# A change to a kernel

A Trainium2 kernel in Tile for eight cores. Each change is traced through the code before it is run; then its result is given, and at the end why.

## The inputs

From the reference program:

~~~python
kernel_name = 'mk_xattn_seq_d1_seqx_r4_61881b'
~~~

The reference program's inputs, by name, type and shape, before any split over the cores:

~~~text
x: bfloat16 [8, 512, 320]
ctx_2048: bfloat16 [8, 1601, 512]
fside_Bx4x4_0: bfloat16 [8, 4, 4]
L0_xattn_w_q: bfloat16 [320, 320]
L0_xattn_w_k: bfloat16 [512, 320]
L0_xattn_w_v: bfloat16 [512, 320]
L0_xattn_w_k_ip: bfloat16 [512, 320]
L0_xattn_w_v_ip: bfloat16 [512, 320]
L0_xattn_w_out: bfloat16 [320, 320]
L0_xattn_b_out: bfloat16 [320]
~~~

## The kernel

This version passes the check below. Parts that the changes do not touch are left out, as marked.

~~~python
import numpy as np
import concourse.bass as bass
import concourse.tile as tile
from concourse import mybir
from concourse.libnrt import get_dma_mask_from_physical, logical_to_physical_core_id
from concourse.libnrt import PhysicalAddress
from concourse.masks import make_identity
BF = mybir.dt.bfloat16
F32 = mybir.dt.float32
ALU = mybir.AluOpType
ACTF = mybir.ActivationFunctionType
AX = mybir.AxisListType
H, DH, D, C = 20, 16, 320, 512
NQ, NK, NIP = 512, 1593, 8
NT = 12
KPAD = 1664
# ... lines 17 to 20 left out
REST = 6
# ... lines 22 to 38 left out
def kernel(tc, ins, outs):
# ... lines 40 to 45 left out
    V, S, P, T = nc.vector, nc.scalar, nc.gpsimd, nc.tensor
    table = nc.inline_tensor(_constants(), name="consts_tab")
    from contextlib import ExitStack
    with ExitStack() as st:
        pool = st.enter_context(tc.tile_pool(name="keep", bufs=1))
        wpool = st.enter_context(tc.tile_pool(name="work", bufs=2))
# ... lines 52 to 54 left out
        ps_p = st.enter_context(tc.psum_pool(name="ps_p", bufs=2))
        PART = [(0, 0, 128), (1, 0, 128), (2, 0, 128), (3, 0, 64), (3, 64, 64)]
        every = [pool.tile([n, 7, D], BF, name=f"every{i}") for i, (_, _, n) in enumerate(PART)]
        rest = [pool.tile([128, D], BF, name=f"res{i}") for i in range(5)]
        res = [rest[i][lo:lo + n, :] for i, (_, lo, n) in enumerate(PART)]
        xi = pool.tile([128, D], BF, name="xi")
        cst = pool.tile([128, 32], F32, name="cst")
        ident = pool.tile([128, 128], BF, name="ident")
# ... lines 63 to 67 left out
        wk_s = pool.tile([128, 4, D], BF, name="wk_s")
        wv_s = pool.tile([128, 4, D], BF, name="wv_s")
        wki_s = pool.tile([128, 4, D], BF, name="wki_s")
        wvi_s = pool.tile([128, 4, D], BF, name="wvi_s")
        wo_s = pool.tile([128, 3, D], BF, name="wo_s")
        wo_p = pool.tile([128, 3, D], BF, name="wo_p")
        bo_s = pool.tile([128, D], BF, name="bo_s")
# ... lines 75 to 78 left out
        V.memset(ident[:], 0.0)
        make_identity(nc, ident[:], nomemset=True)
# ... lines 81 to 83 left out
        nc.sync.dma_start(out=wq_s[0:64, 2, 0:D], in_=wq[256:320, :])
# ... lines 85 to 96 left out
        xT = pool.tile([128, 3, NQ], BF, name="xT")
        QT = pool.tile([128, 3, NQ], BF, name="QT")
        QM = [pool.tile([128, 3, 2, 128], BF, name=f"QM{q}") for q in range(4)]
        cxT = pool.tile([128, 4, KPAD], BF, name="cxT")
        cipT = pool.tile([128, 4, NIP], BF, name="cipT")
        KT = pool.tile([128, 2, KPAD], BF, name="KT")
        KT2 = pool.tile([128, 3, 256], BF, name="KT2")
# ... lines 104 to 109 stand in the diff
        V.memset(warm[:], 0.0)
        every_out = out.rearrange("b (t p) d -> p t b d", p=128)
        with tc.manual_schedule(engines={mybir.EngineType.PE, mybir.EngineType.Activation, mybir.EngineType.DVE}):
            S.activation(out=warm[:], in_=warm[:], func=ACTF.Exp)
            P.tensor_copy(out=wq_s[:, 0:2, 320:384], in_=wq_s[:, 0:2, 256:320])
            P.tensor_copy(out=wq_s[0:64, 2, 320:384], in_=wq_s[0:64, 2, 256:320])
            P.memset(cxT[:, :, 1593:1600], 0.0)
            P.memset(cxT[:, :, 1657:1664], 0.0)
            P.memset(KP[:], 0.0)
            for t in range(13):
                P.memset(VA[:, t, :, :], 1.0)
            P.memset(wo_p[:], 0.0)
            wo_v = wo.rearrange("(u hh d) n -> u hh d n", u=5, hh=4)
            for hh in range(4):
                for k in range(2):
# ... lines 125 to 130 stand in the diff
            wt = wt3[:, 0, :]
            def heat(n):
                for _ in range(n):
                    T.matmul(wt, lhsT=zero[:, 0:128], rhs=zero[:], start=True, stop=True)
            def x_T(t, n, pt=None):
                if pt is None:
                    pt = ps_p.tile([128, 3, 2, 128], BF, name="pt", tag="pp")
                for k in range(n):
                    for c in range(3):
                        T.transpose(pt[0:TRI[c], c, k, :], xs[:, t + k, c * 128:c * 128 + TRI[c]], ident[:])
# ... lines 141 to 143 left out
            def ctx_T(t, early=False):
                pt = ps_p.tile([128, 2, 4, 128], BF, name="pt", tag="pp")
                if t == NT:
                    for c in range(4):
                        T.transpose(pt[:, 0, c, 0:65], cx(t)[0:65, c * 128:(c + 1) * 128], ident[0:65, 0:65])
# ... lines 149 to 152 left out
                for k in range(2):
                    if early and k:
                        pt = ps_p.tile([128, 2, 4, 128], BF, name="pt", tag="pp")
                    if t == 2 and k:
                        pt2, pt = pt, ps_p.tile([128, 2, 4, 128], BF, name="pt", tag="pp")
                    for c in range(4):
                        T.transpose(pt[:, k, c, :], cx(t + k)[:, c * 128:(c + 1) * 128], ident[:])
                    if early and k == 0:
                        S.activation(out=cxT[:, :, t * 128:(t + 1) * 128], in_=pt[:, 0], func=ACTF.Copy)
                    elif early:
# ... lines 163 to 166 left out
                elif not early:
                    V.tensor_copy(out=cxT[:, :, t * 128:(t + 2) * 128].rearrange("p c (t k) -> p t c k", t=2), in_=pt[:])
            def q_proj(g, lo, hi, pq=None):
                n, early = hi - lo, lo == 0 and g < 2
# ... lines 171 to 176 left out
                if early:
                    S.activation(out=QT[:, g, lo:hi], in_=pq[:, 0:n], func=ACTF.Copy)
                else:
                    V.tensor_copy(out=QT[:, g, lo:hi], in_=pq[:, 0:n])
            def masks(qb, g, src=None):
                if src is None:
                    src = QT[:, g, qb * 128:(qb + 1) * 128]
                for hb in range(2):
                    V.tensor_scalar(out=QM[qb][:, g, hb, :], in0=src,
                                    scalar1=cst[:, hb:hb + 1], scalar2=None, op0=ALU.mult)
            def k_proj(s, g, pk=None):
                lo, n, m = s * 256, 256 if s < REST else 128, 128 if g < 2 else 64
                if pk is None:
                    pk = ps_p.tile([128, 512], F32, name="pk", tag="pp")
                for c in range(4):
                    T.matmul(pk[0:m, 0:n], lhsT=wk_s[:, c, g * 128:g * 128 + m], rhs=cxT[:, c, lo:lo + n], start=c == 0, stop=c == 3)
                if g < 2:
                    V.tensor_copy(out=KT[:, g, lo:lo + n], in_=pk[:, 0:n])
                if s == REST:
                    for r in range(m // 32):
                        V.tensor_copy(out=KP[32 * r:32 * r + 32, g, 64 * (r % 2):64 * (r % 2) + 64], in_=pk[32 * r:32 * r + 32, 0:64])
            def k_pair(i):
                pk = ps_p.tile([128, 512], F32, name="pk", tag="pp")
                for c in range(4):
                    for o in range(2):
                        T.matmul(pk[64 * o:64 * o + 64, 0:256], lhsT=wk_s[:, c, 256:320], rhs=cxT[:, c, (4 * i + 2 * o) * 128:(4 * i + 2 * o + 2) * 128],
                                 start=c == 0, stop=c == 3, skip_group_check=True, tile_position=(0, 64 * o))
                V.tensor_copy(out=KT2[:, i, :], in_=pk[:, 0:256])
            def v_proj(t):
                pv = ps_p.tile([128, D], F32, name="pv", tag="pp")
                for c in range(4):
                    T.matmul(pv[:], lhsT=cxT[:, c, t * 128:(t + 1) * 128], rhs=wv_s[:, c, :], start=c == 0, stop=c == 3)
                V.tensor_copy(out=VA[:, t, :, 0:16], in_=pv[:].rearrange("p (h d) -> p h d", h=H))
                if t == NT:
                    va = VA[:, t, :, :].rearrange("p (u k b) d -> p u k b d", k=2, b=2)
                    for k in range(2):
                        V.tensor_scalar(out=va[:, :, k, :, :], in0=va[:, :, k, :, :],
# ... lines 214 to 231 stand in the diff
            banks = []
            for qb in range(4):
                banks += bank_list(qb)
            chunks = []
            k = 0
            while k < len(banks):
                n = 3
                chunks.append(list(range(k, min(k + n, len(banks)))))
                k += n
            where = {}
            def s_mm(ci, ch):
# ... lines 243 to 263 stand in the diff
                             func=ACTF.Exp, bias=SHIFT, scale=0.25)
                for i, b in enumerate(ch):
# ... lines 266 to 272 stand in the diff
                        if jj != j:
                            continue
                        pr, i, _ = where[b]
                        qb, g, r, t, *hf = banks[b][j]
                        for rr in ((r, r + 1) if t == NT else (r,)):
                            for hb in range(2):
                                head = 8 * g + 2 * (rr % 2 if g == 2 else rr) + hb
                                if hf:
                                    for k in range(2):
                                        todo.append((head, t + k, pr[:, i, 2 * j + k, 64 * hb:64 * hb + 64]))
                                elif h is None:
# ... lines 284 to 297 stand in the diff
                        seen.add(key)
            PI = pool.tile([128, 2, NQ], BF, name="PI")
            VWo = pool.tile([128, 2, D], BF, name="VWo")
            bdk = pool.tile([128, 3, 8, NIP], BF, name="bdk")
            bdv = pool.tile([128, 3, 8, NIP], BF, name="bdv")
            sip = pool.tile([128, 4, H, NIP], F32, name="sip")
            mx = pool.tile([128, 4, H], F32, name="mx")
            pn = pool.tile([128, 4, H, NIP], BF, name="pn")
            mk = pool.tile([128, 4, 8], F32, name="mk")
            def ip_kv(w, bd):
                if True:
                    pk = ps_p.tile([128, 3, NIP], F32, name="pki", tag="pp")
                    for g in range(3):
                        for c in range(4):
                            T.matmul(pk[0:TRI[g], g, :], lhsT=w[:, c, g * 128:g * 128 + TRI[g]], rhs=cipT[:, c, :],
# ... lines 313 to 323 left out
            def ip_mask(k):
                yb = cst[:, 13:17].unsqueeze(2).broadcast_to([128, 4, 4])
                if k == 0:
                    P.tensor_copy(out=bx[:], in_=bb_s[:].rearrange("p (m c) -> p m c", m=4))
                    V.tensor_scalar(out=bx[:, :, 0:3:2], in0=bx[:, :, 0:3:2], scalar1=31.0, scalar2=None, op0=ALU.mult)
                    V.tensor_scalar(out=bx[:, :, 1:4:2], in0=bx[:, :, 1:4:2], scalar1=15.0, scalar2=None, op0=ALU.mult)
                elif k == 1:
                    V.tensor_scalar(out=inx[:], in0=bx[:, :, 0], scalar1=cst[:, 12:13], scalar2=None, op0=ALU.is_le)
                    V.tensor_scalar(out=tmp[:], in0=bx[:, :, 2], scalar1=cst[:, 12:13], scalar2=None, op0=ALU.is_ge)
                    P.tensor_tensor(out=inx[:], in0=inx[:], in1=tmp[:], op=ALU.mult)
                elif k == 2:
# ... lines 335 to 337 left out
                    P.tensor_tensor(out=iny[:], in0=iny[:], in1=inx[:].unsqueeze(1).broadcast_to([128, 4, 4]), op=ALU.mult)
# ... lines 339 to 342 left out
            def ip_score(qb):
                pi = ps_p.tile([128, H, NIP], F32, name="pi", tag="pp")
                for g in range(3):
                    n = TRI[g]
                    T.matmul(pi[:, 8 * g:8 * g + n // 16, :].rearrange("p h j -> p (h j)"), lhsT=QT[0:n, g, qb * 128:(qb + 1) * 128],
# ... lines 348 to 350 left out
            def ip_max(qb):
                V.tensor_reduce(out=mx[:, qb, :], in_=sip[:, qb], axis=AX.X, op=ALU.max)
                P.tensor_tensor(out=sip[:, qb], in0=sip[:, qb], in1=mx[:, qb, :].unsqueeze(2).broadcast_to([128, H, NIP]), op=ALU.subtract)
            def ip_exp():
                S.activation(out=sip[:], in_=sip[:], func=ACTF.Exp)
            def ip_norm(qb):
                V.tensor_reduce(out=mx[:, qb, :], in_=sip[:, qb], axis=AX.X, op=ALU.add)
                V.reciprocal(out=mx[:, qb, :], in_=mx[:, qb, :])
                P.tensor_tensor(out=pn[:, qb], in0=sip[:, qb], in1=mx[:, qb, :].unsqueeze(2).broadcast_to([128, H, NIP]), op=ALU.mult)
            def ip_T(c, n):
                pt = ps_p.tile([128, 512], BF, name="pt", tag="pp")
                for qb in range(4):
                    T.transpose(pt[0:n, qb * 128:(qb + 1) * 128],
                                pn[:, qb, 16 * c:16 * c + n // 8, :].rearrange("p h j -> p (h j)"), ident[:])
                V.tensor_copy(out=PI[0:n, c, :], in_=pt[0:n, :])
            def ip_vwo(g):
                n = TRI[g]
                o, m = ((0, 64), (64, 64), (0, 32))[g]
                pw = ps_p.tile([128, D], F32, name="pw", tag="pp")
                T.matmul(pw[o:o + m, :], lhsT=bdv[0:n, g, 0:n // 16, :].rearrange("p h j -> p (h j)"), rhs=wo_s[0:n, g, :], start=True, stop=True)
                V.tensor_copy(out=VWo[o:o + m, g // 2, :], in_=pw[o:o + m, :])
            def xb_add():
                for t in range(4):
                    P.tensor_tensor(out=xb[:, t, :], in0=xs[:, t, :], in1=bo_s[:], op=ALU.add)
# ... lines 375 to 380 stand in the diff
            ones = pool.tile([128, 1], BF, name="ones")
            P.memset(ones[:], 1.0)
            P.memset(fmine[:], 1.0)
# ... lines 384 to 411 stand in the diff
                    pos[i] = ps_p.tile([128, D], F32, name="po", tag="pp")
                po = pos[i]
                qs = slice(qb * 128, qb * 128 + 128)
                if k < 2:
                    m = (128, 32)[k]
                    T.matmul(po[:], lhsT=PI[0:m, k, qs], rhs=VWo[0:m, k, :], start=k == 0, stop=i == 3 and k == 1)
                    if i == 3 and k == 1:
                        V.tensor_tensor(out=xi[:], in0=po[:], in1=xb[:, 3, :], op=ALU.add)
                else:
# ... lines 421 to 459 stand in the diff
                send(4)
            cst_ = ExitStack()
# ... lines 462 to 468 stand in the diff
                    pa = PhysicalAddress.from_phys(dst, node_id=0)
                    if r:
                        mask = get_dma_mask_from_physical(int(arm) % 128, dst)
                        cc.remote_dma(ev[:, r - 1, :], res[i], remote_sem=cc.sems[i], pid=pa.pnc, routing_id=pa.rid, dma_engine_mask=mask)
                    else:
                        if i == 0:
                            cc.wait_entry_barrier(synchronizes=[])
                        nsem = sum(get_dma_mask_from_physical(logical_to_physical_core_id(arm.logical + k, 0, trn_type="TRN2"),
                                                              int(arm) % 128).bit_count() for k in range(1, 8))
                        for j in store:
                            qb, lo, n = PART[j]
                            nc.sync.dma_start(out=every_out[lo:lo + n, qb, 0, :], in_=res[j])
                        for j in store:
                            qb, lo, n = PART[j]
                            cc.wait_inc(cc.sems[j], nsem, acquire=[every[j][:]])
                            nc.sync.dma_start(out=every_out[lo:lo + n, qb, 1:8, :], in_=every[j][:])
            jobs = {}
            def J(name, cols, dve, deps, fn, *a, pp=True, arr=0):
                jobs[name] = (cols, dve, deps.split(), pp, arr, fn, a)
            ARR = {2: 14200, 4: 15000, 6: 15800, 8: 16600, 10: 17400, 12: 17600}
            for t, arr in ARR.items():
                J(f"c{t}", 1024 if t < NT else 512, 598, "", ctx_T, t, arr=arr)
# ... lines 491 to 497 left out
            for t in range(13):
                J(f"v{t}", 1280, 430 if t < NT else 900, f"c{t // 2 * 2}", v_proj, t, arr=22000)
            J("x1", 384, 330, "", x_T, 1, 1, arr=21500)
            J("x2", 768, 600, "", x_T, 2, 2, arr=21500)
            for g in range(3):
                J(f"q{g}r", 384, 198, "x1", q_proj, g, 128, 256)
                J(f"q{g}s", 768, 331, "x2", q_proj, g, 256, 512)
                for qb in range(1, 4):
                    J(f"m{qb}{g}", 0, 330, f"q{g}r" if qb == 1 else f"q{g}s", masks, qb, g, pp=False)
            for k in range(4):
                J(f"ipm{k}", 0, 450 if k == 3 else 250, f"ipm{k - 1}" if k else "", ip_mask, k, pp=False, arr=40000)
            J("xb", 0, 0, "", xb_add, pp=False, arr=40000)
            J("ipk", 500, 405, "c12", ip_kv, wki_s, bdk, arr=26000)
            J("ipv", 500, 405, "c12", ip_kv, wvi_s, bdv, arr=27000)
            for qb in range(4):
                J(f"ips{qb}", 250, 235, "ipk ipm3 m02 " + ("q0s q1s q2s" if qb > 1 else "q0r q1r q2r"), ip_score, qb)
                J(f"ipx{qb}", 0, 250, f"ips{qb}", ip_max, qb, pp=False)
            for g in range(3):
                J(f"ipw{g}", 320, 398, "ipv", ip_vwo, g, arr=30000)
            J("ipe", 0, 0, "ipx0 ipx1 ipx2 ipx3", ip_exp, pp=False)
            for qb in range(4):
                J(f"ipn{qb}", 0, 500, "ipe", ip_norm, qb, pp=False)
            J("ipt0", 512, 331, "ipn0 ipn1 ipn2 ipn3", ip_T, 0, 128)
            J("ipt1", 512, 331, "ipn0 ipn1 ipn2 ipn3", ip_T, 1, 32)
            IP = "ipt0 ipt1 ipw0 ipw1 ipw2 xb"
# ... lines 523 to 528 left out
            k_proj(0, 0)
            pk1 = ps_s.tile([128, 3, 512], F32, name="pk1", tag="sc")
            q_proj(1, 0, 128)
            k_proj(0, 1, pk1[:, 0, :])
            def needs(b):
                r = set()
                for qb, g, _, t, *_ in banks[b]:
                    r.add(f"k{t // 4}p" if g == 2 and t < NT else f"k{t // 2}{g}")
# ... lines 537 to 559 stand in the diff
                    sl = banks[b][j]
                    n += (128 if sl[3] == NT else 64) // (2 if h is not None and len(sl) == 4 else 1)
                return n
            nch = len(chunks)
            SEM_PD, SEM_DP, SEM_AP, SEM_PA, SWITCH, EXP = 200, 100, 174, 200, 109, 1331
            GO, HOLD, SLOTS = 24, 24, 28
            ready = {"c0": 13300, "k00": 14550, "m00": 13800, "m01": 15100, "k01": 15400}
# ... lines 567 to 569 left out
            banks_pp = [14550.0, 15100.0]
            held = {}
            due = {n: 52.0 for n in jobs}
            for n in IP.split():
                due[n] = 56.0
            for k in range(nch):
                for b in chunks[k]:
                    for n in needs(b):
                        due[n] = min(due.get(n, 99), k)
            gdue = [min(b // 3 for b, _, _ in g[0]) + HOLD for g in groups]
            for k, (g, *_) in enumerate(groups):
                for b, j, _ in g:
                    n = f"v{banks[b][j][3]}"
                    due[n] = min(due[n], gdue[k] - 1)
            for _ in range(6):
                for n, job in jobs.items():
# ... lines 586 to 588 left out
            exp_end = []
            left = [0] * nch
            for g in groups:
                for b, _, _ in g[0]:
                    left[b // 3] += 1
            INF = 1e12
            def cyc(t):
                k = int(t // TICK)
                if tick.get(k - 1, 0) < 3060 and t > 17066:
                    return 1 / 1.2
                return 1 / 1.95
            def s_cols(ch):
                n = {}
                for b in ch:
                    for qb, g, r, t, *_ in banks[b]:
                        n[t == NT, r] = n.get((t == NT, r), 0) + 256
# ... lines 605 to 607 left out
            def pe(mode, cols, start, weight):
                t = max(clock["t"], start) + (SWITCH if mode != clock["mode"] else 0)
                end = t + cols * cyc(t)
                k = int(t // TICK)
                tick[k] = tick.get(k, 0) + weight
                clock["t"], clock["mode"] = end, mode
                return end
            def dve(cost, start):
                clock["dve"] = max(clock["dve"], start) + cost
                return clock["dve"]
            def freed():
                return sum(1 for c in range(len(exp_end)) if left[c] == 0)
            def cx_held():
                n = 0
                for i in range(7):
                    n += f"c{2 * i}" not in ready
                return n
            def pp_time():
                return min(banks_pp)
            def pp_take(until):
                i = banks_pp.index(min(banks_pp))
# ... lines 629 to 644 stand in the diff
                    sdur = sc * cyc(now) + SWITCH
                    limit = max(rs, (exp_end[c - 1] if c else 0) - SEM_PA - sdur) + 60
                    if rs <= now:
                        s_mm(c, chunks[c])
                        end = pe("S", sc, rs, sw)
                        exp_end.append(max(exp_end[-1] if c else 0, end + SEM_PA) + EXP * len(chunks[c]) / 3)
                        continue
                else:
                    rs, limit = INF, INF
                t0 = (exp_end[-1] if c else now + EXP) - EXP * c
                sw_f = SWITCH if clock["mode"] != "F" else 0
                sw_a = SWITCH if clock["mode"] != "A" else 0
                cand = []
                for name, job in jobs.items():
                    if all(d in ready for d in job[2]):
                        e = max([now, job[4]] + [ready[d] + SEM_DP for d in job[2]])
                        if job[3]:
                            e = max(e, pp_time() + SEM_DP)
# ... lines 663 to 684 stand in the diff
                    go = ngrp or c - freed() + cx_held() >= GO
                    if go and max(cs) < c and all(v in ready for v in vs):
                        e = max([now] + [exp_end[k] + SEM_AP for k in cs] + [ready[v] + SEM_DP for v in vs])
                        if first:
                            e = max(e, pp_time() + SEM_DP)
                        cand.append((e, "av", None, acols * cyc(now) + sw_a, gdue[ngrp]))
                cand.sort(key=lambda x: x[4])
                late = lambda x: t0 + EXP * x[4] - now - x[3] < URGENT
                pick = None
                for x in cand:
                    if x[0] <= now + 20 and (now + x[3] <= limit or late(x)):
                        pick = x
                        break
                if pick is None:
                    nxt = [x[0] for x in cand if x[0] > now and (x[0] + x[3] <= limit or late(x))] + [rs]
                    if min(nxt) >= INF:
                        nxt = [x[0] for x in cand]
                        assert nxt, (c, ngrp, list(jobs)[:2], clock, banks_pp)
                    t = max(min(nxt), now + 1)
                    clock["t"] = t
                    continue
                _, kind, item, _, _ = pick
                if kind == "job":
                    name = item
                    cols, dc, deps, pp, arr, fn, a = jobs.pop(item)
                    fn(*a)
                    end = pe("F", cols, now, cols) if cols else now
                    if name == "ipe":
                        exp_end[-1] += 627
                        ready[name] = exp_end[-1]
                        continue
                    fin = dve(dc, end + SEM_PD) if dc else end
                    if pp:
                        pp_take(fin)
                    if name.startswith("ipm") or name.startswith("ipx") or name.startswith("ipn"):
# ... lines 720 to 765 stand in the diff
        cst_.close()
        fmin = wpool.tile([1, 1], F32, name="fmin")
        V.tensor_reduce(out=fmin[:], in_=fall[:].rearrange("p r f -> p (r f)"), axis=AX.X, op=ALU.min)
        V.tensor_scalar(out=fbad[:], in0=fmin[:], scalar1=0.5, scalar2=None, op0=ALU.is_lt)
        bad = nc.values_load(fbad[0:1, 0:1], min_val=0, max_val=1, skip_runtime_bounds_check_because="a comparison gives 0 or 1")
        pst.close()
        with tc.If(bad > 0, preferred_fallthrough_block=False), ExitStack() as sst:
            fkeep = sst.enter_context(tc.tile_pool(name="slow1", bufs=1))
            fpool = sst.enter_context(tc.tile_pool(name="slow", bufs=2))
            rall = fkeep.tile([128, 4, D], BF, name="rall")
# ... lines 776 to 778 left out
            for u in range(5):
                if u < 4:
                    V.tensor_copy(out=KU[:, u, :], in_=KT[:, u // 2, 0:NK])
# ... lines 782 to 784 left out
            for t in range(0, NT, 2):
                o = 64 * (t // 2 % 2)
                V.tensor_copy(out=KU[0:64, 4, t * 128:(t + 2) * 128], in_=KT2[o:o + 64, t // 4, :])
            for r in range(2):
                V.tensor_copy(out=KU[32 * r:32 * r + 32, 4, 1536:NK], in_=KP[32 * r:32 * r + 32, 2, 64 * r:64 * r + 57])
            with tc.For_i(0, 4, 1) as qi:
# ... lines 791 to 846 left out
                po = ps_p.tile([128, D], F32, name="pq2", tag="pp")
# ... lines 848 to 855 left out
            with tc.collective(replica_groups=[list(range(8))], shared_outs=[allr[:]], sems=1) as c2:
                for qb in range(4):
                    c2.remote_dma_broadcast_einops(allr[:, :, qb, :], rall[:, qb, :], remote_sem=c2.sems[0], repeat="R p f -> S p R f")
                c2.wait_inc(c2.sems[0], 64, acquire=[allr[:]])
            nc.sync.dma_start(out=out.rearrange("b (t p) d -> p b t d", p=128), in_=allr[:])
~~~

## The check

Each version is built for the chip and then run in the instruction-level simulator with its race detector on. The run must end, and the outputs must be finite and agree with the reference within bounds. A version can fail by a data race, a semaphore race, a deadlock, NaN or inf, wrong values, a read of memory that it has not written, or a refusal by the build. The simulator fills memory that was never written with NaN and refuses most reads of bytes that still belong to an earlier tile. Tile gives a tile its slot at its first write; tiles of one tag take their slots in the order in which the code first writes them, while other ready work may be reordered; a deadlock over slots is found when the kernel is built. The race detector takes semaphore waits and drains, with what follows from them, as order. Queue order serves between TensorE's matmuls and transposes, except in the row-tile case below; on another engine it does not order a compute instruction's write after an earlier compute instruction's read, whatever the distance. It also counts as data races, when nothing orders them, two engines on one PSUM bank and 32-partition quadrant, reads included; two matmuls from different row tiles of one tiling mode into one bank and quadrant; and two Pool instructions in which different Q7 cores both read or both write the same 16 partitions, the cores being counted from each operand's start partition. A wait on an engine's compute instruction covers its earlier compute instructions. Most reads of SBUF or PSUM bytes last written under another tensor's name are refused, padding included.

## Change 1, to the kernel above

~~~diff
--- before.py
+++ after.py
@@ -104,6 +104,7 @@
         KP = pool.tile([128, 3, 128], BF, name="KP")
         VA = pool.tile([128, 13, H, 32], BF, name="VA")
         xb = pool.tile([128, 4, D], F32, name="xb")
+        onh = [pool.tile([128, 3, 2, 32], BF, name=f"onh{k}") for k in range(2)]
         on2 = [pool.tile([128, 3, 4, 32], BF, name=f"on{k}") for k in range(2)]
         warm = pool.tile([128, 1], F32, name="warm")
         V.memset(zero[:], 0.0)
@@ -125,6 +126,7 @@
                     (nc.sync if (hh, k) == (3, 1) else P).dma_start(out=wo_p[32 * hh + 16 * k:32 * hh + 16 * k + 16, 0:3 - k, :], in_=wo_v[k::2, hh].rearrange("u d n -> d u n"))
             for k in range(2):
                 P.memset(on2[k][:], 0.0)
+                P.memset(onh[k][:], 0.0)
             nc.sync.dma_start(out=bo_s[:], in_=bo.rearrange("(o d) -> o d", o=1).broadcast_to([128, D]))
             nc.sync.dma_start(out=bb_s[:], in_=bbox[0].rearrange("(o m) c -> o (m c)", o=1).broadcast_to([128, 16]))
             wt3 = ps_s.tile([128, 3, 512], F32, name="wt", tag="sc")
@@ -214,18 +216,27 @@
                                         scalar1=cst[:, 17 + k:18 + k], scalar2=None, op0=ALU.mult)
             def bank_list(qb):
                 r = []
+                rest = [[(qb, 0, 0, NT), (qb, 1, 0, NT)], [(qb, 0, 2, NT), (qb, 1, 2, NT)]]
+                if qb == 3:
+                    r += rest
+                    for h in range(2):
+                        for s in range(0, 6, 2):
+                            for g in range(2):
+                                for k in range(4):
+                                    r.append([(qb, g, k, 2 * s, h), (qb, g, k, 2 * s + 2, h)])
+                        for t in (0, 4, 8):
+                            for k in range(2):
+                                r.append([(qb, 2, k, t, h), (qb, 2, 2 + k, t + 2, h)])
+                    return r
                 for s in range(6):
                     for g in range(2):
                         for k in range(4):
                             r.append([(qb, g, k, 2 * s), (qb, g, k, 2 * s + 1)])
-                r += [[(qb, 0, 0, NT), (qb, 1, 0, NT)], [(qb, 0, 2, NT), (qb, 1, 2, NT)]]
-                for t in range(0, 12, 4) if qb < 3 else (8,):
+                r += rest
+                for t in range(0, 12, 4):
                     for k in range(4):
                         o = t + 2 * (k // 2)
                         r.append([(qb, 2, k, o), (qb, 2, k, o + 1)])
-                for h in range(2 if qb == 3 else 0):
-                    for k in range(4):
-                        r.append([(qb, 2, k, 2 * (k // 2), h), (qb, 2, k, 4 + 2 * (k // 2), h)])
                 if qb % 2 == 0:
                     r.append([(qb, 2, 0, NT), (qb + 1, 2, 0, NT)])
                 return r
@@ -243,21 +254,19 @@
                 n = len(ch)
                 ps = ps_s.tile([128, 3, 2, 256], F32, name="sc", tag="sc")
                 pr = ppool.tile([128, 3, 4, 128], BF, name="pr", tag="pr")
-                order = [(banks[b][j][3] < NT, j, i) for j in range(2) for i, b in enumerate(ch)]
-                for _, j, i in sorted(order):
-                    for qb, g, r, t, *hf in [banks[ch[i]][j]]:
-                        if hf:
-                            rows, h = slice(32 * r, 32 * r + 32), hf[0]
-                            for k in range(2):
-                                T.matmul(ps[:, i, j, 128 * k:128 * k + 128].rearrange("p (h q) -> p h q", h=2), lhsT=KT2[rows, t // 4, 128 * k:128 * k + 128],
-                                         rhs=QM[qb][rows, g, :, 64 * h:64 * h + 64], start=True, stop=True, tile_position=(rows.start, 0))
-                            continue
-                        if t == NT:
-                            rows = slice(32 * r, 32 * r + 64)
-                            lhsT = KP[rows, g, :]
-                        else:
-                            rows = slice(32 * r, 32 * r + 32)
-                            lhsT = KT[rows, g, t * 128:(t + 1) * 128] if g < 2 else KT2[rows, t // 4, t % 2 * 128:t % 2 * 128 + 128]
+                order = [(banks[b][j][3] < NT, j, k, i) for i, b in enumerate(ch) for j in range(2) for k in range(len(banks[b][j]) - 3)]
+                for _, j, k, i in sorted(order):
+                    qb, g, r, t, *hf = banks[ch[i]][j]
+                    rows = slice(32 * r, 32 * r + (64 if t == NT else 32))
+                    t += k
+                    if t == NT:
+                        lhsT = KP[rows, g, :]
+                    else:
+                        lhsT = KT[rows, g, t * 128:(t + 1) * 128] if g < 2 else KT2[rows, t // 4, t % 2 * 128:t % 2 * 128 + 128]
+                    if hf:
+                        T.matmul(ps[:, i, j, 128 * k:128 * k + 128].rearrange("p (h q) -> p h q", h=2), lhsT=lhsT,
+                                 rhs=QM[qb][rows, g, :, 64 * hf[0]:64 * hf[0] + 64], start=True, stop=True, tile_position=(rows.start, 0))
+                    else:
                         T.matmul(ps[:, i, j, :], lhsT=lhsT, rhs=QM[qb][rows, g, :, :].rearrange("p h q -> p (h q)"), start=True, stop=True,
                                  tile_position=(rows.start, 0))
                 S.activation(out=pr[:, 0:n, :, :].rearrange("p n h q -> p n (h q)"), in_=ps[:, 0:n, :, :].rearrange("p n j q -> p n (j q)"),
@@ -266,7 +275,7 @@
                     where[b] = (pr, i, ci)
             acc = {}
             seen = set()
-            def av(bs, kind):
+            def av(bs, un, kind):
                 for j in range(2):
                     todo = []
                     for b, jj, h in bs:
@@ -284,14 +293,13 @@
                                     todo.append((head, t, pr[:, i, 2 * j + hb, :]))
                                 else:
                                     todo.append((head, t, pr[:, i, 2 * j + hb, 64 * h:64 * h + 64]))
-                    if todo and len(todo[0][2].shape) and any(len(banks[b][0]) == 5 for b, _, _ in bs):
-                        todo.sort(key=lambda x: x[1] % 2)
+                    todo.sort(key=lambda x: x[1] % 2)
                     for head, t, rhs in todo:
                         u, hh = head // 4, head % 4
-                        ka = (qb, min(kind, 2))
+                        ka = (un, kind)
                         if ka not in acc:
-                            acc[ka] = ps_p.tile([128, (4, 1, 2)[ka[1]], 128 if kind < 2 else 64], F32, name="acc", tag="pp")
-                        a, col = acc[ka], kind - 2 if kind > 1 else u % 4
+                            acc[ka] = ps_p.tile([128, 1 if kind else 4, 128 if un < 3 else 64], F32, name="acc", tag="pp")
+                        a, col = acc[ka], u % 4
                         key = (*ka, hh)
                         T.matmul(a[32 * hh:32 * hh + 32, col, :], lhsT=VA[:, t, head, :], rhs=rhs,
                                  start=key not in seen, stop=True, skip_group_check=True, tile_position=(0, 32 * hh))
@@ -375,6 +383,7 @@
             oTs = {}
             us = {}
             lall = pool.tile([128, 4, 20], F32, name="lall")
+            lflat = lall[:].rearrange("p a h -> p (a h)")
             fmine = pool.tile([1, 16], F32, name="fmine")
             fall = pool.tile([1, 8, 16], F32, name="fall")
             fbad = pool.tile([1, 1], mybir.dt.int32, name="fbad")
@@ -384,28 +393,24 @@
             pos = {}
             def normalize(on, u, rl):
                 V.tensor_tensor(out=on, in0=u[:, :, :, 0:16], in1=rl.broadcast_to(list(u.shape[:3]) + [16]), op=ALU.mult)
-            def fin_a(qb, last):
-                if qb not in us:
-                    us[qb] = wpool.tile([128, 5, 4, 32], F32, name="u")
-                    oTs[qb] = wpool.tile([128, 3, 128], BF, name="oT")
-                u, oT, on = us[qb], oTs[qb], on2[qb % 2]
+            def fin_a(un, last):
+                a = 4 if un < 3 else 2
+                if un not in us:
+                    ut = wpool.tile([128, 640], F32, name="u")
+                    us[un] = ut[:, 0:160 * a].rearrange("p (u a d) -> p u a d", u=5, a=a)
+                    oTt = wpool.tile([128, 384], BF, name="oT")
+                    oTs[un] = oTt[:, 0:96 * a].rearrange("p (u q) -> p u q", u=3)
+                u, oT, on = us[un], oTs[un], on2[un % 2] if un < 3 else onh[un - 3]
                 lo, hi = (4, 5) if last else (0, 4)
-                V.transpose(u[:, lo:hi, :, :].rearrange("p u a d -> p (u a d)"), acc[qb, last][:].rearrange("p u q -> p (u q)"))
+                V.transpose(u[:, lo:hi, :, :].rearrange("p u a d -> p (u a d)"), acc[un, last][:].rearrange("p u q -> p (u q)"))
                 rl = wpool.tile([128, 5, 4, 1], F32, name="rl")
-                V.reciprocal(out=rl[:, lo:hi], in_=u[:, lo:hi, :, 16:17])
+                V.reciprocal(out=rl[:, lo:hi, 0:a], in_=u[:, lo:hi, :, 16:17])
                 for k in range(1 if last else 2):
-                    normalize(on[:, lo // 2:(hi + 1) // 2, :, 16 * k:16 * k + 16], u[:, lo + k:hi:2], rl[:, lo + k:hi:2])
-                V.tensor_copy(out=lall[:, qb, lo * 4:hi * 4], in_=u[:, lo:hi, :, 16])
+                    normalize(on[:, lo // 2:(hi + 1) // 2, :, 16 * k:16 * k + 16], u[:, lo + k:hi:2], rl[:, lo + k:hi:2, 0:a])
+                first = un * 20 if un < 4 else 70
+                V.tensor_copy(out=lflat[:, first + lo * a:first + hi * a], in_=u[:, lo:hi, :, 16])
                 lo, hi = (2, 3) if last else (0, 2)
                 V.transpose(oT[:, lo:hi, :].rearrange("p u q -> p (u q)"), on[:, lo:hi].rearrange("p u a d -> p (u a d)"))
-            def fin_half(h):
-                u, oT, on = us[3], oTs[3], on2[1]
-                a = slice(2 * h, 2 * h + 2)
-                V.transpose(u[:, 4, a, :].rearrange("p a d -> p (a d)"), acc[3, 2][:, h, :])
-                rl = wpool.tile([128, 5, 4, 1], F32, name="rl")
-                V.reciprocal(out=rl[:, 4:5, a], in_=u[:, 4:5, a, 16:17])
-                normalize(on[:, 2:3, a, 0:16], u[:, 4:5, a, :], rl[:, 4:5, a])
-                V.transpose(oT[:, 2, 64 * h:64 * h + 64], on[:, 2, a, :].rearrange("p a d -> p (a d)"))
             def fin_step(i, k):
                 qb = PART[i][0]
                 if k == 0:
@@ -421,39 +426,40 @@
                     T.matmul(po[:], lhsT=oTs[qb][:, k - 2, :], rhs=wo_p[:, k - 2, :], start=False, stop=k == 4)
                 if k == 4:
                     V.tensor_tensor(out=res[i], in0=po[:], in1=xb[:, qb, :], op=ALU.add)
-            def out_start():
-                po = pos["tail"] = ps_p.tile([128, D], F32, name="po", tag="pp")
-                T.matmul(po[:], lhsT=ident[:], rhs=xi[:], start=True, stop=False)
-                for u in range(2):
-                    T.matmul(po[:], lhsT=oTs[3][:, u, :], rhs=wo_p[:, u, :], start=False, stop=u == 1)
-            def out_half(h):
+            def half_step(h, k):
                 o = slice(64 * h, 64 * h + 64)
-                po = pos["tail"][o, :]
-                T.matmul(po, lhsT=oTs[3][:, 2, o], rhs=wo_p[:, 2, :], start=False, stop=True, skip_group_check=True, tile_position=(0, 64 * h))
-                S.activation(out=res[3 + h], in_=po, func=ACTF.Copy)
+                if k == 0:
+                    pos["half", h] = ps_p.tile([128, D], F32, name="po", tag="pp")
+                po = pos["half", h][o, :]
+                lhsT, rhs = (oTs[3 + h][:, k - 1, :], wo_p[:, k - 1, :]) if k else (ident[:, o], xi[:])
+                T.matmul(po, lhsT=lhsT, rhs=rhs, start=k == 0, stop=k == 3, tile_position=(0, 64 * h))
+                if k == 3:
+                    if h:
+                        S.activation(out=res[3 + h], in_=po, func=ACTF.Copy)
+                    else:
+                        V.tensor_copy(out=res[3 + h], in_=po)
             oks = [pool.tile([128, 1], F32, name=f"ok{k}") for k in range(2)]
             def check(src, k):
                 n = src.shape[1]
-                cl = wpool.tile([128, 76], F32, name="cl")
+                cl = wpool.tile([128, 78], F32, name="cl")
                 V.tensor_scalar(out=cl[:, 0:n], in0=src, scalar1=LOW, scalar2=HIGH, op0=ALU.max, op1=ALU.min)
                 V.tensor_tensor(out=cl[:, 0:n], in0=cl[:, 0:n], in1=src, op=ALU.is_equal)
                 V.tensor_reduce(out=oks[k][:], in_=cl[:, 0:n], axis=AX.X, op=ALU.min)
-            lflat = lall[:].rearrange("p a h -> p (a h)")
             def fin_last():
-                u, oT, on, a = us[3], oTs[3], on2[1], slice(2, 4)
+                u, oT, on = us[4], oTs[4], onh[1]
                 lv = u[:, 4, :, 16]
                 rl = wpool.tile([128, 1, 2, 1], F32, name="rl2")
-                cl = wpool.tile([128, 4], F32, name="cl2")
+                cl = wpool.tile([128, 2], F32, name="cl2")
                 okb = wpool.tile([128, 1], BF, name="okb")
-                V.transpose(u[:, 4, a, :].rearrange("p a d -> p (a d)"), acc[3, 2][:, 1, :])
-                V.reciprocal(out=rl[:], in_=u[:, 4:5, a, 16:17])
+                V.transpose(u[:, 4, :, :].rearrange("p a d -> p (a d)"), acc[4, 1][:, 0, :])
+                V.reciprocal(out=rl[:], in_=u[:, 4:5, :, 16:17])
                 V.tensor_scalar(out=cl[:], in0=lv, scalar1=LOW, scalar2=HIGH, op0=ALU.max, op1=ALU.min)
-                normalize(on[:, 2:3, a, 0:16], u[:, 4:5, a, :], rl[:])
+                normalize(on[:, 2:3, :, 0:16], u[:, 4:5, :, :], rl[:])
                 V.tensor_tensor(out=cl[:], in0=cl[:], in1=lv, op=ALU.is_equal)
-                V.transpose(oT[:, 2, 64:128], on[:, 2, a, :].rearrange("p a d -> p (a d)"))
+                V.transpose(oT[:, 2, :], on[:, 2, :, :].rearrange("p a d -> p (a d)"))
                 V.tensor_reduce(out=oks[1][:], in_=cl[:], axis=AX.X, op=ALU.min)
                 V.tensor_tensor(out=okb[:], in0=oks[0][:], in1=oks[1][:], op=ALU.mult)
-                out_half(1)
+                half_step(1, 3)
                 pc = ps_p.tile([1, 1], F32, name="pc", tag="pp")
                 T.matmul(pc[:], lhsT=okb[:], rhs=ones[:], start=True, stop=True)
                 V.tensor_scalar(out=fmine[:, 0:1], in0=pc[:], scalar1=127.5, scalar2=None, op0=ALU.is_ge)
@@ -462,7 +468,7 @@
             cc = cst_.enter_context(tc.collective(replica_groups=[list(range(8))], shared_outs=[e[:] for e in every] + [fall[:]], sems=6))
             def send(i):
                 ev = every[i]
-                store = {3: [], 4: [3, 4]}.get(i, [i])
+                store = [i]
                 for arm in tc.SwitchCoreId([mybir.EngineType.Pool] + [mybir.EngineType.SP] * bool(store), n=128):
                     r = arm.logical % 8
                     dst = logical_to_physical_core_id(arm.logical - r, 0, trn_type="TRN2")
@@ -537,23 +543,17 @@
                     r.add(f"m{qb}{g}")
                 return r
             groups = []
-            for qb in range(4):
-                own = [(b, [j for j in range(2) if banks[b][j][0] == qb]) for b in range(len(banks))]
+            pairs = lambda lst: [lst[k:k + 2] for k in range(0, len(lst), 2)]
+            for un in range(5):
+                qb, h = (un, None) if un < 3 else (3, un - 3)
+                own = [(b, [(b, j, h) for j in range(2) if banks[b][j][0] == qb and banks[b][j][4:] in ((), (h,))]) for b in range(len(banks))]
                 own = [x for x in own if x[1]]
-                g2 = [x for x in own if banks[x[0]][0][1] == 2]
-                main = [x for x in own if x not in g2]
-                def flat(lst, h=None):
-                    return [(b, j, h) for b, js in lst for j in js if h is None or len(banks[b][j]) == 4 or banks[b][j][4] == h]
-                cut = lambda lst: [lst[k:k + 2] for k in range(0, len(lst), 2)]
-                if qb < 3:
-                    part = [(flat(p), 0) for p in cut(main)] + [(flat(p), 1) for p in cut(g2)]
-                else:
-                    part = [(flat(p), 0) for p in cut(main)]
-                    part += [(flat(p, h), 2 + h) for p in [g2[:1]] + [g2[1:3], g2[3:5], g2[5:6], g2[6:8], g2[8:9], g2[9:11], g2[11:12], g2[12:]] for h in range(2)]
-                    part = [p for p in part if p[0]]
-                ks = [k for _, k in part]
-                for k, (p, kind) in enumerate(part):
-                    groups.append((p, qb, kind, kind not in ks[:k], kind not in ks[k + 1:]))
+                for kind in range(2):
+                    sel = [x for x in own if (banks[x[0]][0][1] == 2) == kind]
+                    last = [x for x in sel if x[0] in chunks[-1]] if un == 4 else []
+                    part = [[y for _, z in p for y in z] for p in pairs(sel[:len(sel) - len(last)]) + [[x] for x in last]]
+                    for k, p in enumerate(part):
+                        groups.append((p, un, kind, k == 0, k == len(part) - 1))
             def a_cols(g):
                 n = 0
                 for b, j, h in g:
@@ -629,16 +629,15 @@
                 banks_pp[i] = until
                 return i
             ngrp = 0
-            outs_left = [0, 1, 2, 3]
             URGENT = 0
-            steps = [0] * 4
-            TOTAL = [5, 5, 5, 2]
+            steps = [0] * 6
+            TOTAL = [5, 5, 5, 2, 4, 3]
             half = {}
-            last_a = max(k for k, g in enumerate(groups) if g[2] == 2)
-            while len(exp_end) < nch - 1 or ngrp < last_a or jobs or steps != TOTAL:
+            last_a = min(k for k, g in enumerate(groups) if any(b in chunks[-1] for b, _, _ in g[0]))
+            while len(exp_end) < nch or ngrp < last_a or jobs or steps != TOTAL:
                 now = clock["t"]
                 c = len(exp_end)
-                s_ok = c < nch - 1 and all(n in ready for b in chunks[c] for n in needs(b)) and c - freed() + cx_held() < SLOTS
+                s_ok = c < nch and all(n in ready for b in chunks[c] for n in needs(b)) and c - freed() + cx_held() < SLOTS
                 if s_ok:
                     rs = max([ready[n] + SEM_DP for b in chunks[c] for n in needs(b)] + ([exp_end[c - 2] + SEM_AP] if c > 1 else []))
                     sc, sw = s_cols(chunks[c])
@@ -663,22 +662,25 @@
                         if name == "ipe" and e > now:
                             continue
                         cand.append((e, "job", name, job[0] * cyc(now) + (sw_f if job[0] else 0), due[name]))
-                for i in range(4):
-                    k, qb = steps[i], PART[i][0]
+                for i in range(6):
+                    k = steps[i]
                     if k == TOTAL[i]:
                         continue
-                    if k < 2:
-                        ok = (("fb", qb) in held if i < 3 else c >= nch - 16) and all(n in ready for n in IP.split())
-                        e = max([now] + ([pp_time() + SEM_DP] if k == 0 else []) + [ready.get(n, 0) + SEM_DP for n in IP.split()])
+                    e = max([now] + ([pp_time() + SEM_DP] if k == 0 else []))
+                    if i < 4 and k < 2:
+                        ok = (("fb", i) in held or i == 3 and c >= nch - 34) and all(n in ready for n in IP.split())
+                        e = max([e] + [ready.get(n, 0) + SEM_DP for n in IP.split()])
                     else:
-                        key = ("fb" if i < 3 else "fa", qb)
-                        ok = key in held and (i < 3 or c == nch)
-                        e = max(now, held.get(key, 0) + SEM_DP, exp_end[-2] + SEM_AP if i == 3 else 0)
+                        key = ("fa", 4) if i == 5 else ("fb", i - (i > 3))
+                        ok = key in held and steps[3] == 2
+                        if i < 3:
+                            ok = key in held
+                        e = max(e, held.get(key, 0) + SEM_DP)
                     if ok:
                         cand.append((e, "out", i, 320 * cyc(now) + sw_f, c))
                     break
                 if ngrp < last_a:
-                    g, qb, kind, first, end = groups[ngrp]
+                    g, un, kind, first, end = groups[ngrp]
                     cs = [b // 3 for b, _, _ in g]
                     vs = {f"v{banks[b][j][3]}" for b, j, _ in g}
                     acols = a_cols(g)
@@ -720,46 +722,40 @@
                         fin += 600
                     ready[name] = fin
                 elif kind == "av":
-                    g, qb, kind, first, end = groups[ngrp]
+                    g, un, kind, first, end = groups[ngrp]
                     ngrp += 1
                     if first:
-                        held["acc", qb, kind] = pp_take(INF)
+                        held["acc", un, kind] = pp_take(INF)
                     cols = a_cols(g)
                     fin = pe("A", cols, now, cols)
                     for b, _, _ in g:
                         left[b // 3] -= 1
-                    av(g, kind)
+                    av(g, un, kind)
                     if end:
                         start = max(clock["dve"], fin + SEM_PD)
-                        fin_a(qb, kind)
-                        banks_pp[held["acc", qb, kind]] = start + (598, 198, 140)[kind]
-                        held["fb" if kind else "fa", qb] = dve((1900, 1000, 850)[kind], fin + SEM_PD)
+                        fin_a(un, kind)
+                        w = 1 if un < 3 else 2
+                        banks_pp[held["acc", un, kind]] = start + (598, 198)[kind] / w
+                        held["fb" if kind else "fa", un] = dve((1900, 1000)[kind] / w + 100, fin + SEM_PD)
+                        if (un, kind) == (4, 0):
+                            check(lflat[:, 0:78], 0)
+                            dve(600, 0)
                 else:
                     k = steps[item]
                     steps[item] += 1
-                    fin_step(item, k)
+                    if item < 4:
+                        fin_step(item, k)
+                    else:
+                        half_step(item - 4, k)
                     end = pe("F", 320, now, 320)
                     if k == 0:
                         half[item] = pp_take(INF)
-                    if item == 3 and k == 1:
+                    if k == TOTAL[item] - 1 and item != 5:
                         banks_pp[half[item]] = dve(402, end + SEM_PD)
-                    if k == 4:
-                        t = dve(402, end + SEM_PD)
-                        banks_pp[half[item]] = t
-                        send(item)
-            early = [g for g in groups[last_a:] if all(b not in chunks[-1] for b, _, _ in g[0])]
-            final = groups[last_a + len(early):]
-            av(*early[0][:3:2])
-            fin_half(0)
-            check(lflat[:, 0:76], 0)
-            s_mm(nch - 1, chunks[-1])
-            out_start()
-            for g in early[1:]:
-                av(*g[:3:2])
-            out_half(0)
-            send(3)
-            for g in final:
-                av(*g[:3:2])
+                        if item != 3:
+                            send(min(item, 3))
+            for g in groups[last_a:]:
+                av(*g[:3])
             fin_last()
         cc.remote_dma_broadcast_einops(fall[:], fmine[:], remote_sem=cc.sems[5], repeat="R p f -> S p R f")
         cc.wait_inc(cc.sems[5], 16, acquire=[fall[:]])
~~~

### Trace

1. The hunks, in order.
 - Buffers: new SBUF `onh`, two `[128,3,2,32]` BF tiles, 384 B per partition each, zeroed by Pool.
 - `bank_list`: for `qb == 3` every non-NT bank becomes half-query (five-tuples with `h`), two K tiles per slot `j`; g=2 banks now pair `(qb,2,k,t,h)` with `(qb,2,2+k,t+2,h)`.
 - `s_mm`: new order key and operand choice; PSUM tag "sc".
 - `av`: keyed by `un` (0..4); `acc` shapes, tag "pp".
 - `lflat` moves up. `fin_a` takes `un`, with views of `u`, `oT`; `fin_half` goes.
 - `half_step` replaces `out_start`/`out_half`. `check` width becomes 78. `fin_last` uses `onh[1]`.
 - `send`: `store = [i]`.
 - `groups`, `steps`, `TOTAL`, `last_a`, the tail of the scheduling loop.

2. Bank counts. For qb 0 to 2: 48 + 2 + 12 = 62, plus one NT pair for qb 0 and 2, so 63, 62, 63. For qb 3: 2 + 2·(24 + 6) = 62. The total is 250, so `nch` = 84 and the last chunk holds only bank 249. Banks 188 and 189 are `rest`, 190–213 are h=0 with g 0/1, 214–219 are h=0 with g=2, 220–243 and 244–249 the same for h=1. The old qb 3 count was 48 + 2 + 4 + 8 = 62, so the totals agree.

3. Which PSUM bank does a score matmul write? `ps = ps_s.tile([128, 3, 2, 256], F32, ...)`: one `i` spans 2·256·4 = 2048 B, exactly one PSUM bank, and `j` chooses its half. So both slots of one entry in `banks` land in one bank, over all 128 partitions (all four quadrants), since lhsT has 128 columns.

4. Which row tiles write it? `rows = slice(32 * r, 32 * r + (64 if t == NT else 32))` and `tile_position=(rows.start, 0)`.
 - First trip, bank 0: `(0,0,0,0)` and `(0,0,0,1)`, r = 0 for both. One row tile.
 - Full-query g=2: `(qb,2,k,o)` and `(qb,2,k,o+1)`, equal r. One row tile.
 - NT banks: `(qb,0,0,NT)`, `(qb,1,0,NT)`, r = 0 for both; then 2 and 2; the cross-qb bank is 0 and 0.
 - qb 3, g 0/1: `(qb, g, k, 2 * s, h), (qb, g, k, 2 * s + 2, h)`, equal r.
 - qb 3, g=2: `r.append([(qb, 2, k, t, h), (qb, 2, 2 + k, t + 2, h)])`. Bank 214 has r = 0 in j=0 and r = 2 in j=1; bank 249 has r = 1 and r = 3. These are different row tiles.
 The removed line paired `(qb, 2, k, 2 * (k // 2), h)` with `(qb, 2, k, 4 + 2 * (k // 2), h)`, one r for both slots.

5. Is r = 2+k the right place for the data? `k_pair` writes tiles 4i, 4i+1 to rows 0–63 and 4i+2, 4i+3 to rows 64–127. For t+2, KT2 rows from 64 are needed, so r = 2, 3 is correct in value. The choice is arithmetically sound; the concern is only the shared bank.

6. Does anything order the two row tiles? Chunk 72 is banks 216, 217, 218. Its order is `sorted` on (flag, j, k, i): six matmuls with j=0, then six with j=1. For i=0 (bank 216: `(3,2,0,4,0)`, `(3,2,2,6,0)`) the j=0 matmuls use tile (32·0, 0) and write columns 0–127 and 128–255 of the first half; three to six queue places later the j=1 matmuls use tile (64, 0) and write the second half of the same bank. All are 32-row, 128-column tiles, one tiling mode. No `wait`, drain or other engine stands between them; the Exp activation reads only after all twelve. Disjoint columns do not help, because the conflict goes by bank and quadrant.

7. Could queue order serve? The Trainium skill's PSUM page says that different row tiles cannot access one PSUM bank at the same time, that software must synchronise them, and that two such writes into one bank and quadrant raised the collision error. Its TensorE page says matmuls from different row groups run concurrently. Tile gives two TensorE instructions queue order only, which it states is insufficient across row tiles. The check's detector counts exactly this pair. No dependency on data exists either: the j=1 operands are KT2 and QM[3], ready long before, so no semaphore wait on the j=0 result arises. The conflict occurs in all twelve g=2 banks of qb 3, on every schedule.

8. Could something end the run earlier? Space first: `onh` adds 768 B per partition. `u` stays at 640 fp32 and `oT` at 384 bf16; `cl` grows by 8 B while `cl2` shrinks.

9. Is `lflat` whole when read? un 0–2 write 0–59; un 3 starts at 60 with a=2: kind 0 fills 60–67, kind 1 68–69. un 4 starts at 70: kind 0 fills 70–77. `check(lflat[:, 0:78], 0)` is emitted after `fin_a(4, 0)`, hence after all of these. The last two sums are tested in `fin_last` from `u[:, 4, :, 16]`.

10. Does `av` see every V tile? `vs` names only `banks[b][j][3]`, not t+1 for half banks. Groups for un 0 come first and name every t from 0 to 12 before un 3 is emitted, so all v jobs are issued earlier; DVE's VA writes then precede through Tile's tracking.

11. Slot cycle on "pp" (2 slots)? `acc` for one (un, kind) is held at a time, beside one `po`. Item 4 needs ("fb", 3) and finishes with k=3 before item 5 starts, because of the `break`. Item 5 needs ("fa", 4), takes one slot and keeps it beside acc[4,1]. In `fin_last` the transpose ends acc[4,1] before `pc` is needed, and `half_step(1, 3)` precedes it. No cycle appears.

12. Are the new operands legal? `half_step` writes 64 partitions at `tile_position=(0, 64 * h)`, matching `pos["half", h][o, :]`. `fin_a` with a=2 transposes 256 columns into a 256-column view. `xi` is written by `fin_step(3, 1)`, and `steps[3] == 2` gates items 4 and 5. `onh` is fully zeroed before `normalize` fills parts. The `send` loop stores each part once, 3 and 4 now separately.

13. Weighing. No build refusal, slot cycle or unwritten read shows in the printed lines. The g=2 banks of qb 3 put row tiles k and 2+k into the same PSUM bank and quadrants, unordered, and the detector would be expected to stop there, first around chunk 71 (bank 214). Forecast: a data race between TensorE writes.

Verdict before the run: it fails with a data race (chance of passing: 5 in 100).

### Result

The version failed with a data race.

~~~text
concourse.bass_interp.WorkerRaceCondition: Worker process crashed during simulation: 1 (exit code 1), 2 (exit code 1), 3 (exit code 1), 4 (exit code 1), 5 (exit code 1), 6 (exit code 1), 7 (exit code 1), 8 (exit code 1)
Worker 1 raised bass_rust.PsumBankConflict: PSUM bank conflict (core 0): PE WRITE(sc_2918) and the earlier PE WRITE(sc_2918) both use PSUM bank 4, partitions 0-31, and nothing orders them: the earlier instruction is PE instruction #3394 and engine PE is only synchronized with PE instructions through #3168. PSUM collision: two Tensor Engine matmuls from different row tiles (stationary operands at SBUF partitions 0 and 64, tiling mode 32x128) write the same PSUM bank quadrant (partitions 0-127 and 0-127) without ordering. The PE array runs different row tiles of one tiling mode concurrently; on  [cut]
Prior Instruction I-2924 :  PE Matmult out=[dt.float32@sc_2918_set+640:[[1536, 128], [1, 128]]] in=[dt.bfloat16@QM3_169_set+512:[[768, 32], [128, 2], [1, 64]], dt.bfloat16@KT2_173_set+128:[[768, 32], [1, 128]]] start_tensor_calc=True stop_tensor_calc=True tile_size=(32, 128) tile_position=(0, 0) ldweights=False  layer=timed_kernel
Current Instruction I-2927 :  PE Matmult out=[dt.float32@sc_2918_set+768:[[1536, 128], [1, 128]]] in=[dt.bfloat16@QM3_169_set+49664:[[768, 32], [128, 2], [1, 64]], dt.bfloat16@KT2_173_set+49152:[[768, 32], [1, 128]]] start_tensor_calc=True stop_tensor_calc=True tile_size=(32, 128) tile_position=(64, 0) ldweights=False  layer=timed_kernel
Prior Instruction Traceback:
File "kernel.py", line 647, in kernel
s_mm(c, chunks[c])
File "kernel.py", line 267, in s_mm
T.matmul(ps[:, i, j, 128 * k:128 * k + 128].rearrange("p (h q) -> p h q", h=2), lhsT=lhsT,
~~~

## Trying a fix

Step 4, with step 13, found this fault. `sc` offsets 640 and 768 are `i` = 1, `j` = 0 and 1; SBUF partitions 0 and 64 are `r` = 0 and 2: bank 214 in chunk 71. Each pair of slots needs one `r`, at the same bank count.

~~~diff
--- before.py
+++ after.py
@@ -225,7 +225,10 @@
                                 for k in range(4):
                                     r.append([(qb, g, k, 2 * s, h), (qb, g, k, 2 * s + 2, h)])
-                        for t in (0, 4, 8):
-                            for k in range(2):
-                                r.append([(qb, 2, k, t, h), (qb, 2, 2 + k, t + 2, h)])
+                        for k in range(0 if h else 4):
+                            o = 8 + 2 * (k // 2)
+                            r.append([(qb, 2, k, o), (qb, 2, k, o + 1)])
+                        for k in range(4):
+                            o = 2 * (k // 2)
+                            r.append([(qb, 2, k, o, h), (qb, 2, k, o + 4, h)])
                     return r
                 for s in range(6):
~~~

Every pair now has one `r`. Tiles 8 to 11 take four full-query banks, shared by both halves, and tiles 0 to 7 take four per half: twelve as before, so 62 and 250 stand and bank 249 stays last. `groups` and `av` already serve full banks for both halves. The shared chunks are held longer, but only 22 chunks follow bank 188, below 28 slots. A second fault in the untested tail or left-out lines remains possible. Chance of passing: 80 in 100.

The patched version passed the check.

The run confirms that the mixed pairs were the fault and that no second fault stops the check; the patched version was not run on a chip. The patch cures it, with no added wait. It gives up half-query scores for the group-2 tiles 8 to 11, so the first half also needs those full-query banks. "only 22 chunks follow bank 188" is off by one: 22 counts its own chunk 62.

## Why change 1 failed

The deciding rule is in the message and in the Trainium skill's PSUM page: different row tiles of one tiling mode must not write one bank and quadrant at once, and queue order does not separate them. Before the change every pair of slots kept one `r`, the removed half-query pairs included.

A run on a chip would be expected to suffer too: that page measured error 1004 for such pairs at four or more fp32 columns, and these write 128 (this kernel on a chip: not run).

The trace in hindsight. The forecast before the first run was right. Steps 4 and 6 decided it: two row tiles in one PSUM bank, with no wait between them.

Step 6 is false in one count: "three to six queue places later". In chunk 72 the i=0 matmuls stand at places 0, 3, 6 and 9, so the distances from j=0 to j=1 run from three to nine. The finding does not depend on it.

The other numbers recount: 250 banks, 84 chunks, 12 mixed g=2 banks, `lflat` 0–77. The race was raised in simulation, so the build had already accepted the failing version: the space of step 8, the slots of step 11 and the build's part of step 12 held. For the values and reads of steps 9, 10 and 12 the failing run stopped too early, though the patched version keeps those lines and passes.

To carry over. When a change re-pairs matmuls that share one PSUM bank, compare the row tile (`tile_position` row) of every pair: different row tiles of one tiling mode that write one bank and quadrant need an order beyond the TensorE queue, even on disjoint columns.
